# Ordering of the per-block indirect accumulate DMAs in the expert combine phase (GpSimd `add_rows`, semaphores `added`)

A Trainium2 kernel in raw Bass, reviewed for correctness before it was run.

## The reference

~~~python
import numpy as np
import jax
import jax.numpy as jnp
def _softmax(x, axis=-1):
    return jax.nn.softmax(x, axis=axis)
def _gelu(x):
    return jax.nn.gelu(x, approximate=True)
def _silu(x):
    return jax.nn.silu(x)
def _sigmoid(x):
    return jax.nn.sigmoid(x)
def _layernorm(x, axis=-1, eps=1e-05):
    m = jnp.mean(x, axis=axis, keepdims=True)
    v = jnp.var(x, axis=axis, keepdims=True)
    return (x - m) / jnp.sqrt(v + eps)
def _scatter_add(tgt, idx, src, axis=0):
    return tgt.at[idx].add(src)
def _segment_sum(src, seg, n):
    return jax.ops.segment_sum(src, seg, n)
kernel_name = 'mk_seq_postln_d1_jaxref_r8_d91f28'
def setup_inputs(seed: int=0):
    np.random.seed(seed)
    _w = jnp.asarray
    def _L0_attn_setup():
        import jax, jax.numpy as jnp
        import numpy as np
        HIDDEN = 256
        HEADS = 16
        HEAD_DIM = HIDDEN // HEADS
        NEG = -10000000000.0
        key = jax.random.key(seed)
        k1, k2, k3 = jax.random.split(key, 3)
        x = jax.random.normal(k1, (2, 256, HIDDEN), dtype=jnp.float32)
        w_qkv = jax.random.normal(k2, (HIDDEN, 3 * HIDDEN), dtype=jnp.float32) / np.sqrt(HIDDEN)
        w_out = jax.random.normal(k3, (HIDDEN, HIDDEN), dtype=jnp.float32) / np.sqrt(HIDDEN)
        return {'x': x, 'w_qkv': w_qkv, 'w_out': w_out}
    _L0_attn_in = _L0_attn_setup()
    def _L0_ffn_setup():
        import jax, jax.numpy as jnp
        import numpy as np
        E = 16
        D = 256
        H = 176
        HS = 2 * 176
        TOP_K = 6
        ROUTE_SCALE = 1.0
        key = jax.random.key(seed)
        ks = jax.random.split(key, 16)
        s = 0.02
        return {'x': jax.random.normal(ks[0], (4, 128, D), dtype=jnp.float32), 'gate_w': jax.random.normal(ks[1], (E, D), dtype=jnp.float32) * s, 'gate_b': jax.random.normal(ks[2], (E,), dtype=jnp.float32) * s, 'w1': jax.random.normal(ks[3], (E, H, D), dtype=jnp.float32) * s, 'b1': jax.random.normal(ks[4], (E, H), dtype=jnp.float32) * s, 'w2': jax.random.normal(ks[5], (E, D, H), dtype=jnp.float32) * s, 'b2': jax.random.normal(ks[6], (E, D), dtype=jnp.float32) * s, 'w3': jax.random.normal(ks[7], (E, H, D), dtype=jnp.float32) * s, 'b3': jax.random.normal(ks[8], (E, H), dtype=jnp.float32) * s, 'ws1': jax.random.normal(ks[9], (HS, D), dtype=jnp.float32) * s, 'bs1': jax.random.normal(ks[10], (HS,), dtype=jnp.float32) * s, 'ws2': jax.random.normal(ks[11], (D, HS), dtype=jnp.float32) * s, 'bs2': jax.random.normal(ks[12], (D,), dtype=jnp.float32) * s, 'ws3': jax.random.normal(ks[13], (HS, D), dtype=jnp.float32) * s, 'bs3': jax.random.normal(ks[14], (HS,), dtype=jnp.float32) * s}
    _L0_ffn_in = _L0_ffn_setup()
    _d = {'L0_attn_x': _L0_attn_in['x'], 'L0_attn_w_qkv': _L0_attn_in['w_qkv'], 'L0_attn_w_out': _L0_attn_in['w_out'], 'L0_ffn_gate_w': _L0_ffn_in['gate_w'], 'L0_ffn_gate_b': _L0_ffn_in['gate_b'], 'L0_ffn_w1': _L0_ffn_in['w1'], 'L0_ffn_b1': _L0_ffn_in['b1'], 'L0_ffn_w2': _L0_ffn_in['w2'], 'L0_ffn_b2': _L0_ffn_in['b2'], 'L0_ffn_w3': _L0_ffn_in['w3'], 'L0_ffn_b3': _L0_ffn_in['b3'], 'L0_ffn_ws1': _L0_ffn_in['ws1'], 'L0_ffn_bs1': _L0_ffn_in['bs1'], 'L0_ffn_ws2': _L0_ffn_in['ws2'], 'L0_ffn_bs2': _L0_ffn_in['bs2'], 'L0_ffn_ws3': _L0_ffn_in['ws3'], 'L0_ffn_bs3': _L0_ffn_in['bs3']}
    _x0 = _d['L0_attn_x']
    _d['L0_attn_x'] = jax.random.normal(jax.random.fold_in(jax.random.key(seed), 1), (8, 512, 256), dtype=_x0.dtype)
    del _x0
    return _d
def reference(L0_attn_x, L0_attn_w_qkv, L0_attn_w_out, L0_ffn_gate_w, L0_ffn_gate_b, L0_ffn_w1, L0_ffn_b1, L0_ffn_w2, L0_ffn_b2, L0_ffn_w3, L0_ffn_b3, L0_ffn_ws1, L0_ffn_bs1, L0_ffn_ws2, L0_ffn_bs2, L0_ffn_ws3, L0_ffn_bs3):
    def _L0_attn_ref(x, w_qkv, w_out):
        import jax, jax.numpy as jnp
        import numpy as np
        HIDDEN = 256
        HEADS = 16
        HEAD_DIM = HIDDEN // HEADS
        NEG = -10000000000.0
        b, s, _ = x.shape
        qkv = x @ w_qkv
        qkv = qkv.reshape(b, s, 3, HEADS, HEAD_DIM)
        q, k, v = (qkv[:, :, 0], qkv[:, :, 1], qkv[:, :, 2])
        scale = jnp.sqrt(jnp.float32(HEAD_DIM)).astype(x.dtype)
        q = q / scale
        scores = jnp.einsum('bqhd,bkhd->bhqk', q, k)
        causal_mask = jnp.arange(s)[:, None] >= jnp.arange(s)[None, :]
        scores = jnp.where(causal_mask[None, None], scores, NEG)
        attn = jax.nn.softmax(scores, axis=-1)
        out = jnp.einsum('bhqk,bkhd->bqhd', attn, v).reshape(b, s, HIDDEN)
        return out @ w_out
    def _L0_ffn_ref(x, gate_w, gate_b, w1, b1, w2, b2, w3, b3, ws1, bs1, ws2, bs2, ws3, bs3):
        import jax, jax.numpy as jnp
        import numpy as np
        E = 16
        D = 256
        H = 176
        HS = 2 * 176
        TOP_K = 6
        ROUTE_SCALE = 1.0
        shape = x.shape
        xf = x.reshape(-1, shape[-1])
        scores = xf @ gate_w.T
        probs = jax.nn.softmax(scores.astype(jnp.float32), axis=-1)
        biased = probs + gate_b
        _, idx = jax.lax.top_k(biased, TOP_K)
        weights = jnp.take_along_axis(probs, idx, axis=1) * ROUTE_SCALE
        weights = weights.astype(x.dtype)
        onehot = jax.nn.one_hot(idx, E, dtype=weights.dtype)
        cw = jnp.einsum('tk,tke->te', weights, onehot)
        def expert_step(y, params):
            W1, B1, W2, B2, W3, B3, c = params
            h = jax.nn.silu(xf @ W1.T + B1) * (xf @ W3.T + B3)
            out = h @ W2.T + B2
            return (y + c[:, None] * out, None)
        y0 = jnp.zeros_like(xf)
        y, _ = jax.lax.scan(expert_step, y0, (w1, b1, w2, b2, w3, b3, cw.T))
        z = jax.nn.silu(xf @ ws1.T + bs1) * (xf @ ws3.T + bs3) @ ws2.T + bs2
        return (y + z).reshape(shape)
    x = L0_attn_x
    x = _layernorm(x + _L0_attn_ref(x, L0_attn_w_qkv, L0_attn_w_out), axis=-1)
    x = _layernorm(x + _L0_ffn_ref(x, L0_ffn_gate_w, L0_ffn_gate_b, L0_ffn_w1, L0_ffn_b1, L0_ffn_w2, L0_ffn_b2, L0_ffn_w3, L0_ffn_b3, L0_ffn_ws1, L0_ffn_bs1, L0_ffn_ws2, L0_ffn_bs2, L0_ffn_ws3, L0_ffn_bs3), axis=-1)
    return x
_drawn_inputs = setup_inputs
def setup_inputs(seed=0):
    import zlib
    import numpy as np
    out = dict(_drawn_inputs(seed))
    spreads = {}
    factors = {'L0_ffn_gate_w': 8.0,
     'L0_ffn_gate_b': 8.0,
     'L0_ffn_w1': 8.0,
     'L0_ffn_b1': 8.0,
     'L0_ffn_w2': 8.0,
     'L0_ffn_b2': 26.424,
     'L0_ffn_w3': 8.0,
     'L0_ffn_b3': 8.0,
     'L0_ffn_ws1': 2.863,
     'L0_ffn_bs1': 23.304,
     'L0_ffn_ws2': 2.816,
     'L0_ffn_bs2': 14.499,
     'L0_ffn_ws3': 2.832,
     'L0_ffn_bs3': 25.831}
    for name, (base, spread) in spreads.items():
        noise = np.random.default_rng([zlib.crc32(name.encode()), seed]).standard_normal(out[name].shape)
        drawn = base * np.exp(spread * noise) if base else spread * noise
        out[name] = jnp.asarray(drawn.astype(out[name].dtype))
    for name, factor in factors.items():
        out[name] = (out[name] * factor).astype(out[name].dtype)
    return out
~~~

## The kernel before

This version passed the check below.

Parts that the change does not touch are left out, as marked.

~~~python
from contextlib import ExitStack
import numpy as np
import concourse.bass as bass
from concourse import mybir
P = 128
B, S, D = 8, 512, 256
HEADS, HD = 16, 16
E, H, HS, TOP_K = 16, 176, 352, 6
KD = D // P
QT = S // P
GH = 4
NG = HEADS // GH
SUBS = 8
STACK = 6 * HD
SHIFT_ROWS = 3
Q_BLOCKS = (0, 0, 0, 1, 1, 2)
K_BLOCKS = (0, 1, 2, 0, 1, 0)
FILLS = 11
T_ALL = B * S
PAY = 276
ID_COL = D + E
CAP = T_ALL + P
UNUSED_ROW = E * CAP
BLOCKS = 208
UNROLL = 8
HK = H // 2
UP, W2_AT = 2 * H, 4 * H
W_COLS = W2_AT + 2 * D
W_E = 2 * W_COLS
BIAS_AT, BIAS_K, DOWN_K = 96, 98, 100
ST = 3
HALF = 2
HT_TOK = HALF * P
HALVES = T_ALL // HT_TOK
HC1 = 10
T1 = ST * HC1
T_SH = ST * HALVES
EPS = 1e-5
MASKED = -1e30
TAKEN = -3.0e38
TWO_ONES = float(np.array([0x3F803F80], np.uint32).view(np.float32)[0])
ABOVE_ALL = 3.3e38
PROB_FILLS = [(kt, (2 * pair + i,)) for kt in (0, 1) for pair in range(2) for i in range(2)] + [
    (kt, (2 * pair, 2 * pair + 1)) for kt in (2, 3) for pair in range(2)]
PROB_FILLS_OF_SUB = [(0, 1), (2, 3), (4, 5), (6, 7), (8,), (9,), (10,), (11,)]
SF = len(PROB_FILLS)
ST_BANKS, SM_BANKS = 2, 3
assert SF % ST_BANKS == 0
SCORE_FILLS = (
    [(3, (h,)) for h in range(4)] + [(2, (h,)) for h in range(4)] + [(1, (0, 1)), (1, (2, 3)), (0, (0, 1, 2, 3))]
)
FILLS_OF_SUB = [
# ... lines 53 to 57 left out
MISC = {
# ... lines 59 to 63 left out
REST_AT = {(0, 2): 0, (0, 3): 1, (0, 6): 2, (0, 7): 3}
PARTS_AT = {(0, 3): 0, (0, 4): 1, (0, 7): 2, (1, 0): 3}
SUM_AT = {(1, 4): 0, (1, 6): 1}
STATS_AT = {(1, 5): 0, (1, 6): 1}
INVERSE_AT = (1, 7)
NORMALIZE_AT = {(2, 1): 0, (2, 2): 1}
ROUTE_AT = {(3, 1): 0, (3, 2): 1, (3, 4): 2, (3, 5): 3, (3, 6): 4}
SOFTMAX_AT = (3, 2)
SHIFT_AT = {(0, 3): 0, (0, 5): 1, (1, 3): 0, (1, 4): 1, (2, 2): 0, (2, 3): 1, (3, 1): 0, (3, 3): 1}
SPLIT_X_AT, LOW_X_AT = (3, 1), (3, 3)
ATTEND_AT = {1: 1, 2: 2, 3: 3}
READ_AT, ROWS_AT, RECIP_AT, NORM_AT, ATTEND_FIRST_AT = 3, 5, 5, 6, 7
PE_ORDER = [
# ... lines 77 to 81 left out
MAXIMA_AHEAD = [
# ... lines 83 to 87 left out
PROBS_AHEAD = [
# ... lines 89 to 93 left out
NEXT_BATCH = ("q0", "k0", "q1", "k1", "v0", "v1")
QK = NEXT_BATCH[:4]
BATCH_BEFORE = ("t0", "t1", "p0", "p1", "x0", "x1", "r", "d")
PROLOGUE = ["q0", "k0", "q1", "k1", "v0", "v1", "m"]
EPILOGUE = list(BATCH_BEFORE)
WARM_UP = 9
SCATTERS_AT = {(0, 1): 1, (0, 4): 1, (0, 6): 1}
# ... lines 101 to 103 left out
SCATTERS_LAST = {(0, s): 1 for s in (1, 2, 3, 4, 5, 6)}
# ... lines 105 to 107 left out
RANK_AT = (0, 0)
ROWS_TILE = 1
FIRST_W_AT = {(0, 4): 0, (1, 0): 1, (1, 4): 2, (2, 0): 3, (2, 6): 4, (3, 2): 5}
EPILOGUE_AT = {2: ("t0", "t1"), 4: ("p0", "p1"), 6: ("x0", "x1"), 8: ("r",), 10: ("d",)}
NORMALIZE_TILE, SOFTMAX_TILE, STORE_X1_TILE, RANK_TILE = 5, 9, 8, 10
SCATTERS_UP_TO_INVERSE = 9
TABLE_TILES = (11, 12, 14)
W_ITEMS = ST + E
W_ORDER = (0, 1, 14, 2, 3, 4, 5, 6, 7, 8, 9, 10, 11, 12, 13, 15)
W_ITEM_AT = {2: 6, 4: 7, 6: 8, 9: 9, 12: 10, 14: 11, 16: 12, 18: 13, 20: 14}
W_LOAD_AT = {13: 12, 15: 13, 17: 14}
W_FRONT, W_ON_SP = max(W_ITEM_AT.values()) + 1, min(W_LOAD_AT.values())
LATE_W = W_ITEMS - W_FRONT
LATE_TURNS = 2
LATE_W_AT = {4 * m + 2 + half: (m, half) for m in range(LATE_W) for half in range(2)}
LATE_LOAD_AT = {4 * m + 3: m for m in range(LATE_W)}
LATE_CHECK = 4
assert all((e - (E - TOP_K)) * T_ALL >= P * UNROLL * (LATE_TURNS + 1) for e in W_ORDER[W_FRONT - ST:])
AFTER_SCORES, AFTER_ATTEND, AFTER_ROUTER, AFTER_RANK, AFTER_TABLES, AFTER_SCATTER = 2, 5, 9, 12, 13, 15
FINAL_ORDER = (10, 0, 1, 11, 2, 3, 12, 4, 5, 13, 6, 7, 14, 8, 9, 15)
FINAL_FROM = DVE_LOW_UP_TO = T1 + 6
SPLIT_FIRST_X1_AT = (3, 4)
CLEARED, CONSTS = 10, 15
# ... lines 131 to 141 left out
MISC_FIRST = [k for k in MISC if has(0, k[0], MISC[k])]
# ... lines 143 to 151 left out
FILLS_BEFORE_EPILOGUE = (
# ... lines 153 to 157 left out
def postln_layer(nc, xT, x, wqk, wv, wo, gw, gb, ws, we, b13, b2s, out):
    fp32, f32r, bf16 = mybir.dt.float32, mybir.dt.float32r, mybir.dt.bfloat16
    i32, u32 = mybir.dt.int32, mybir.dt.uint32
    ALU, ACT, AX = mybir.AluOpType, mybir.ActivationFunctionType, mybir.AxisListType
# ... lines 162 to 164 left out
    def sem(name):
        return ctx.enter_context(nc.semaphore(name))
    def sb(name, shape, dt=fp32, where=ctx):
        return where.enter_context(nc.sbuf_tensor(name, shape, dt))
    def sa(name, shape, dt=fp32):
        return sb(name, shape, dt, phase_a)
    with ctx:
        x1_d = nc.dram_tensor("x1_d", (T_ALL + P, D), fp32).ap()
        z_d = nc.dram_tensor("z_d", (T_ALL + P, D), fp32).ap()
        x1T_d = nc.dram_tensor("x1T_d", (B, P, KD, S), fp32).ap()
        xs_d = nc.dram_tensor("xs_d", (E * CAP + P, PAY), fp32).ap()
# ... lines 176 to 198 left out
        XT = [sa(f"xT_{n}", [P, KD, S], f32r) for n in ("hi", "lo")]
        WQK = [sa(f"wqk_{n}", [P, KD, 4, P], f32r) for n in ("hi", "lo")]
        WV = [sa(f"wv_{n}", [P, KD, D], f32r) for n in ("hi", "lo")]
# ... lines 202 to 214 left out
        WO = [sa(f"wo_{n}", [P, KD, D], f32r) for n in ("hi", "lo")]
        GW = sa("gw_hi_lo", [P, KD, 2 * E], f32r)
# ... lines 217 to 273 left out
        W = [w_shared[:, :, n] for n in range(2)]
# ... lines 275 to 290 left out
        psum = ctx.enter_context(nc.psum_tensor("psum", [P, 8, S], fp32))
# ... lines 292 to 296 left out
        PROLOGUE_BANKS = [psum[:, n, :] for n in (2, 0, 1, 3, 6, 7)]
# ... lines 298 to 386 left out
        y_out = sem("y_out")
        added = [sem(f"added{n}") for n in range(2)]
        fin_loaded = [sem(f"fin_loaded{n}") for n in range(HALVES)]
        fin_sum = sem("fin_sum")
# ... lines 391 to 400 left out
        LAST = B - 1
        STEPS_R = 11
        STORED = 32
        SCATTERS = QT * TOP_K
        TABLE_STEPS = 11
        RANKED = 3
# ... lines 407 to 429 left out
        def _(sp):
# ... lines 431 to 588 left out
            for n in range(2):
                sp.wait_ge(added[n], 16 * (BLOCKS // 2))
            for i in FINAL_ORDER:
                load_final(i)
# ... lines 593 to 596 left out
        def _(pe):
# ... lines 598 to 721 left out
            def iteration(b, par):
                whole = isinstance(b, int)
                for g in range(NG):
                    G = 4 * b + g
# ... lines 726 to 904 left out
        def _(act):
# ... lines 906 to 941 left out
            def misc_stage(b, g, stage, no, misc=None):
# ... lines 943 to 963 left out
                elif stage == "m":
                    G = 4 * b + (g + 1)
# ... lines 966 to 997 left out
            def iteration(b, par):
                whole = isinstance(b, int)
                for g in range(NG):
                    G = 4 * b + g
# ... lines 1002 to 1070 left out
            def weigh(j0, k, early):
                act.wait_ge(y_full, j0 + (k + 1))
                act.wait_ge(combine_done, j0 + (k + 1))
                if not (early and k < 4):
                    act.wait_ge(added[k % 2], 8 * j0 + 16 * (k // 2 - 1))
                elif k == 0:
                    for n in range(2):
# ... lines 1078 to 1185 left out
        def _(dve):
# ... lines 1187 to 1370 left out
            def iteration(b, par):
                whole = isinstance(b, int)
                for g in range(NG):
                    G = 4 * b + g
# ... lines 1375 to 1522 left out
                cols = slice(W2_AT * half, W_COLS if half else W2_AT)
                dve.wait_ge(late_w_hi, 2 * m + half + 1)
                nc.vector.tensor_tensor(w_all[:, e, 1, cols], late_raw[:, cols], w_all[:, e, 0, cols].bitcast(fp32),
                                        ALU.subtract).then_inc(late_w_lo, 1)
            def blocks(j0, first, last):
                for k in range(UNROLL):
                    if not (first and k < 2):
                        low_h(*moved(j0, k - 2))
                    if not (last and k == UNROLL - 1):
                        low_x(*moved(j0, k + 1), first)
                        weights_of(*moved(j0, k + 1))
                    block_hide(j0, k)
                    if isinstance(j0, int) and j0 + k in LATE_W_AT:
                        split_late_w(*LATE_W_AT[j0 + k])
            def final_stats(m):
                i = FINAL_ORDER[m]
                dve.wait_ge(fin_sum, m + 1)
                if i >= HC1:
                    dve.wait_ge(down_done, ST * (i + 1))
                    nc.vector.tensor_tensor(fin_x[i][:], y_ps[i % 2].rearrange("p (q d) -> p q d", q=HALF), fin_x[i][:],
                                            ALU.add).then_inc(z_done, 1)
                    dve.wait_ge(z_done, i + 1)
                for q in range(HALF):
                    last = nc.vector.bn_stats(fin_stats[:, m, q, :], fin_x[i][:, q, :])
                last.then_inc(fin_stats_done, 1)
                dve.wait_ge(fin_stats_done, m + 1)
                settle(dve, passed_dve)
                for q in range(HALF):
                    last = nc.vector.bn_aggr(fin_mv[:, m, q, :], fin_stats[:, m, q, :])
                last.then_inc(fin_mv_done, 1)
                if m % 2:
                    two = slice(m - 1, m + 1)
                    dve.wait_ge(fin_mv_done, m + 1)
                    nc.vector.tensor_scalar(fin_var[:, two, :], fin_mv[:, two, :, 1], EPS, None, ALU.add).then_inc(
                        fin_var_done, 1)
            def final_shift(k):
                two = slice(2 * k, 2 * k + 2)
                dve.wait_ge(fin_rstd_done, k + 1)
                nc.vector.scalar_tensor_tensor(fin_shift[:, two, :], fin_mv[:, two, :, 0], -1.0, fin_rstd[:, two, :],
                                               ALU.mult, ALU.mult).then_inc(fin_shift_done, 1)
            def low_t(stage):
                no, k = epilogue_fill(stage), int(stage[1])
                dve.wait_ge(misc_free[no[0]], no[1])
                nc.vector.tensor_tensor(t_lo[:, k, :], t_raw[:, k, :], t_hi[:, k, :].bitcast(fp32),
                                        ALU.subtract).then_inc(t_lo_done, 1)
            for T in range(T1):
                for stage in EPILOGUE_AT.get(T - 1, ()):
                    if stage[0] in "tx":
                        low_t(stage)
                hide(T)
                if T >= 1:
                    low(T - 1)
                if split_x1_of(T) is not None:
                    low_x1(split_x1_of(T))
                if T in W_ITEM_AT:
                    split_w(W_ITEM_AT[T])
                if T >= 5 and (T - 5) % ST == 0:
                    shared_out((T - 5) // ST)
                epilogue(T)
            low(T1 - 1)
            shared_out(HC1 - 1)
            low_x(0, 0, True)
            weights_of(0, 0)
            by_blocks(dve, blocks)
            end = BLOCKS - UNROLL
            low_h(end, UNROLL - 2)
            hide(T1)
            low_h(end, UNROLL - 1)
            hide(T1 + 1)
            low(T1)
            low_x1(HC1 + 1)
            for T in range(T1 + 2, FINAL_FROM + HALVES):
                if T < T_SH:
                    hide(T)
                if T - 1 < DVE_LOW_UP_TO:
                    low(T - 1)
                if T < T_SH and split_x1_of(T) is not None:
                    low_x1(split_x1_of(T))
                m = T - FINAL_FROM
                if m >= 3 and m % 2:
                    final_shift((m - 3) // 2)
                if m >= 0:
                    final_stats(m)
            final_shift(HALVES // 2 - 1)
        @block.gpsimd
        def _(pool):
            def mask(G, kt):
                pool.wait_ge(exp_done, SF * G + (4, 8, 10, 12)[kt])
                settle(pool, passed_pool)
                diag = probs[kt][:, :, 0:P]
                nc.gpsimd.affine_select(out=diag, in_=diag, pattern=[[0, GH], [1, P]], compare_op=ALU.is_ge,
                                        fill=0.0, base=0, channel_multiplier=-1).then_inc(mask_done, 1)
            def split_x(nb):
                pool.wait_ge(xT_hi_done, nb + 1)
                nc.gpsimd.tensor_tensor(XT[1][:], xT_raw[:], XT[0][:].bitcast(fp32), ALU.subtract).then_inc(
                    xT_lo_done, 1)
            def misc_stage(b, g, stage, no):
                t = b - 1
                if stage[0] in "tx":
                    k = int(stage[1])
                    pool.wait_ge(misc_free[no[0]], no[1])
                    nc.gpsimd.tensor_tensor(t_lo[:, k, :], t_raw[:, k, :], t_hi[:, k, :].bitcast(fp32),
                                            ALU.subtract).then_inc(t_lo_done, 1)
            def last_part(nb, tile):
                part, half = parts[tile % 2], tile // 2
                pool.wait_ge(part_m_done, 4 * nb + (tile + 1))
                nc.gpsimd.tensor_tensor(part[2][:, half, :], rest[:, tile % 2, :], part[1][:, half, :],
                                        ALU.subtract).then_inc(part_l_done, 1)
            def inverse_std(ready, step, c):
                tiles = slice(0, QT)
                pool.wait_ge(ready, 4 * c + 4)
                settle(pool, passed_pool)
                nc.gpsimd.tensor_scalar(var_eps[:, tiles], mean_var[:, tiles, 1], EPS, None, ALU.add).then_inc(
                    step, 1)
                pool.wait_ge(step, 2 * c + 1)
                nc.gpsimd.tensor_tensor(rstd[:, tiles], var_eps[:, tiles], half_neg[:, tiles], ALU.pow).then_inc(
                    step, 1)
            def iteration(b, par):
                whole = isinstance(b, int)
                for g in range(NG):
                    G = 4 * b + g
                    for s in range(SUBS):
                        if (g, s) == INVERSE_AT and not (whole and b == 0):
                            inverse_std(ln_step, rstd_step, b - 1)
                        if s % 2:
                            mask(G, s // 2)
                        stage = MISC.get((g, s))
                        if stage and has(b, g, stage):
                            misc_stage(b, g, stage, fill_no(b, (g, s)))
                        if (g, s) in PARTS_AT and not (whole and b == LAST):
                            last_part(b + 1, PARTS_AT[g, s])
                        scatters = SCATTERS_LAST if b == LAST else SCATTERS_AT
                        if (g, s) in scatters and not (whole and b < 2):
                            done = sum(scatters[k] for k in scatters if k < (g, s))
                            for n in range(done, done + scatters[g, s]):
                                scatter(b - 2, par, n)
            def scatter(t, tp, n):
                if n == 0:
                    pool.wait_ge(index_done, t + 1)
                    settle(pool, passed_pool)
                nc.gpsimd.indirect_dma_start(
                    out=xs_d[:, :], out_offset=bass.IndirectOffsetOnAxis(ap=index[tp][:, n:n + 1], axis=0),
                    in_=x1p[tp][:, n // TOP_K, :], in_offset=None).then_inc(scattered[tp], 16)
            nc.gpsimd.memset(ident[:], 0.0).then_inc(cleared, 1)
            nc.gpsimd.memset(ident_bf[:], 0.0).then_inc(cleared, 1)
            nc.gpsimd.memset(causal[:], 0.0).then_inc(cleared, 1)
            nc.gpsimd.memset(half_neg[:], -0.5)
            for n in range(2):
                nc.gpsimd.memset(values[n][:, :, :, HD:32], 0.0).then_inc(cleared, 1)
            nc.gpsimd.memset(before[:], 1.0).then_inc(cleared, 1)
            nc.gpsimd.memset(pad_block[:], 0.0).then_inc(cleared, 1)
            for n in range(2):
                nc.gpsimd.memset(x1p[n][:, :, ID_COL:PAY], 0.0).then_inc(cleared, 1)
            pool.wait_ge(cleared, CLEARED)
            for m in (ident, ident_bf):
                nc.gpsimd.affine_select(out=m[:], in_=m[:], pattern=[[-1, P]], compare_op=ALU.not_equal, fill=1.0,
                                        base=0, channel_multiplier=1).then_inc(consts, 1)
            nc.gpsimd.affine_select(out=causal[:], in_=causal[:], pattern=[[-1, P]], compare_op=ALU.is_ge,
                                    fill=MASKED, base=0, channel_multiplier=1).then_inc(consts, 1)
            for n in range(2):
                nc.gpsimd.memset(values[n][:, :, :, HD:HD + 1], 1.0).then_inc(consts, 1)
            nc.gpsimd.affine_select(out=before[:], in_=before[:], pattern=[[1, P]], compare_op=ALU.is_gt, fill=0.0,
                                    base=0, channel_multiplier=-1).then_inc(consts, 1)
            nc.gpsimd.iota(pad_block[:, ID_COL:ID_COL + 1].bitcast(i32), pattern=[[1, 1]], base=T_ALL,
                           channel_multiplier=1).then_inc(consts, 1)
            for n in range(2):
                nc.gpsimd.iota(x1p[n][:, :, ID_COL:ID_COL + 1].bitcast(i32), pattern=[[P, QT]], base=n * S,
                               channel_multiplier=1).then_inc(consts, 1)
            nc.gpsimd.iota(carry[:], pattern=[[CAP, E]], base=1, channel_multiplier=0,
                           allow_small_or_imprecise_dtypes=True).then_inc(consts, 1)
            nc.gpsimd.iota(step[:], pattern=[[CAP, E], [P, T_ALL // P]], base=1, channel_multiplier=0,
                           allow_small_or_imprecise_dtypes=True).then_inc(consts, 1)
            nc.gpsimd.iota(block_no[:], pattern=[[P, 2]], base=0, channel_multiplier=1,
                           allow_small_or_imprecise_dtypes=True).then_inc(consts, 1)
            nc.gpsimd.iota(expert_no[:], pattern=[[1, E]], base=0, channel_multiplier=0,
                           allow_small_or_imprecise_dtypes=True).then_inc(consts, 1)
            for tile in range(4):
                last_part(0, tile)
            split_x(1)
            for b in range(B):
                iteration(b, b % 2)
            def low(T):
                pool.wait_ge(h_hi_done, T + 1)
                nc.gpsimd.tensor_tensor(h_lo[T % 2][:], hidden[T % 2][:], h_hi[T % 2][:].bitcast(fp32),
                                        ALU.subtract).then_inc(h_lo_done, 1)
            def bias_rows():
                pool.wait_ge(wt_lo, W_FRONT)
                for n in range(2):
                    pool.wait_ge(scattered[n], 16 * SCATTERS * (B // 2))
                for n in range(2):
                    nc.gpsimd.memset(hb_hi[n][P // 2:P, KD - 1, :].bitcast(fp32), 0.0).then_inc(cleared, 1)
                pool.wait_ge(cleared, CLEARED + 2)
                for n in range(2):
                    ones_at = hb_hi[n][BIAS_AT:P, KD - 1, :]
                    nc.gpsimd.affine_select(out=ones_at, in_=ones_at.bitcast(fp32), pattern=[[0, P]],
                                            compare_op=ALU.is_ge, fill=1.0, base=1,
                                            channel_multiplier=-1).then_inc(hb_ones, 1)
            def add_rows(j0, k, early):
                pool.wait_ge(y_out, j0 + (k + 1))
                if not (early and k < 2):
                    pool.wait_ge(added[k % 2], 8 * j0 + 16 * (k // 2))
                elif k == 0:
                    for n in range(2):
                        pool.wait_ge(z_stored[n], 16 * (HC1 // 2))
                    pool.wait_ge(z_set, 32)
                else:
                    pool.wait_ge(x1_stored, STORED * (B + 1))
                settle(pool, passed_pool)
                nc.gpsimd.indirect_dma_start(
                    out=(x1_d, z_d)[k % 2][:, :], out_offset=bass.IndirectOffsetOnAxis(ap=tokens[:, k:k + 1], axis=0),
                    in_=y_sb[k % 4][:], in_offset=None, compute_op=ALU.add).then_inc(added[k % 2], 16)
            def blocks(j0, first, last):
                for k in range(UNROLL):
                    add_rows(j0, k, first)
            def final_sum(m):
                i = FINAL_ORDER[m]
                pool.wait_ge(fin_loaded[i], 32)
                nc.gpsimd.tensor_tensor(fin_x[i][:], fin_x[i][:], fin_z[i][:], ALU.add).then_inc(fin_sum, 1)
            for n in range(SCATTERS):
                if n == SCATTERS_UP_TO_INVERSE:
                    inverse_std(ln_step, rstd_step, LAST)
                scatter(LAST - 1, 1 - LAST % 2, n)
            for n in range(SCATTERS):
                scatter(LAST, LAST % 2, n)
            bias_rows()
            by_blocks(pool, blocks)
            def final_inverse(k):
                two = slice(2 * k, 2 * k + 2)
                pool.wait_ge(fin_var_done, k + 1)
                nc.gpsimd.tensor_tensor(fin_rstd[:, two, :], fin_var[:, two, :],
                                        half_neg[:].rearrange("p (m q) -> p m q", q=HALF), ALU.pow).then_inc(
                    fin_rstd_done, 1)
            for T in range(DVE_LOW_UP_TO, FINAL_FROM + HALVES):
                m = T - FINAL_FROM
                if T < T_SH:
                    low(T)
                if m == 0:
                    final_sum(0)
                    final_sum(1)
                if m >= 2 and m % 2 == 0:
                    final_inverse((m - 2) // 2)
                if m + 2 < HALVES:
                    final_sum(m + 2)
            final_inverse(HALVES // 2 - 1)
def laid_out(i):
    f = {k: np.asarray(v) for k, v in i.items()}
    x = f["L0_attn_x"]
    wqkv = f["L0_attn_w_qkv"].reshape(KD, P, 3, 2, HEADS // 2, HD)
    wqk = wqkv[:, :, 0:2].transpose(1, 0, 3, 2, 5, 4).reshape(P, KD * 4 * P)
    wv = f["L0_attn_w_qkv"].reshape(KD, P, 3, D)[:, :, 2].transpose(1, 0, 2).reshape(P, KD * D)
    ws = np.zeros((ST, P, 6, P), np.float32)
    b13 = np.zeros((P, 2, ST), np.float32)
    padded = np.zeros((ST * P, D), np.float32)
    for n, (w, bias) in enumerate((("L0_ffn_ws1", "L0_ffn_bs1"), ("L0_ffn_ws3", "L0_ffn_bs3"))):
        padded[0:HS] = f[w]
        ws[:, :, 2 * n:2 * n + 2, :] = padded.reshape(ST, P, KD, P).transpose(0, 3, 2, 1)
        column = np.zeros(ST * P, np.float32)
        column[0:HS] = f[bias]
        b13[:, n, :] = column.reshape(ST, P).T
    padded[0:HS] = f["L0_ffn_ws2"].T
    ws[:, :, 4:6, :] = padded.reshape(ST, P, KD, P)
    we = np.zeros((E, P, W_COLS), np.float32)
    for n, name in enumerate(("L0_ffn_w1", "L0_ffn_w3")):
        w = f[name].transpose(0, 2, 1).reshape(E, KD, P, H)
        for k in range(KD):
            we[:, :, k * UP + n * H:k * UP + n * H + H] = w[:, k]
    w2 = f["L0_ffn_w2"].transpose(0, 2, 1).reshape(E, KD, HK, D)
    for k in range(KD):
        we[:, 0:HK, W2_AT + k * D:W2_AT + k * D + D] = w2[:, k]
    for row in range(2):
        we[:, BIAS_AT + row, W2_AT:W2_AT + H] = f["L0_ffn_b1"]
        we[:, BIAS_AT + row, W2_AT + H:W2_AT + UP] = f["L0_ffn_b3"]
        we[:, BIAS_AT + 2 + row, W2_AT + D:W_COLS] = f["L0_ffn_b2"]
    return {
        "xT": np.concatenate([x, x[:1]]).reshape(B + 1, S, KD, P).transpose(0, 3, 2, 1),
        "x": x.reshape(B, QT, P, D).transpose(0, 2, 1, 3),
        "wqk": wqk,
        "wv": wv,
        "wo": f["L0_attn_w_out"].reshape(KD, P, D).transpose(1, 0, 2).reshape(P, KD * D),
        "gw": f["L0_ffn_gate_w"].T.reshape(KD, P, E).transpose(1, 0, 2),
        "gb": np.broadcast_to(f["L0_ffn_gate_b"], (P, E)),
        "ws": ws,
        "we": we,
        "b13": b13,
        "b2s": np.broadcast_to(f["L0_ffn_bs2"], (P, D)),
    }
def kernel(**inputs):
    import concourse.bacc as bacc
    from concourse.bass_utils import run_bass_kernel_spmd as run
    nc = bacc.Bacc("TRN2", target_bir_lowering=False, num_devices=1)
    arrays, args = {}, {}
    for name, a in laid_out(inputs).items():
        a = np.ascontiguousarray(a)
        arrays[f"in_{name}"] = a
        args[name] = nc.dram_tensor(f"in_{name}", a.shape, mybir.dt.from_np(a.dtype), kind="ExternalInput").ap()
    args["out"] = nc.dram_tensor("out_0", (B, P, QT, D), mybir.dt.float32, kind="ExternalOutput").ap()
    postln_layer(nc, **args)
    got = run(nc, [arrays], core_ids=[0]).results[0]["out_0"]
    return np.ascontiguousarray(got.transpose(0, 2, 1, 3)).reshape(B, S, D)
~~~

## The change

The combine phase adds each expert block's 128 weighted rows into DRAM with an indirect accumulate DMA, even blocks into `x1_d` and odd blocks into `z_d`. The change lets the GpSimd queue issue a block's accumulate as soon as its `y_out` tick arrives, without first waiting for the previous accumulate into the same tensor. The first two blocks keep their start-up waits. Reuse of the four `y_sb` buffers stays governed by ScalarE's wait on `added` in `weigh`.

~~~diff
--- before.py
+++ after.py
@@ -1719,9 +1719,9 @@
                                             channel_multiplier=-1).then_inc(hb_ones, 1)
             def add_rows(j0, k, early):
                 pool.wait_ge(y_out, j0 + (k + 1))
                 if not (early and k < 2):
-                    pool.wait_ge(added[k % 2], 8 * j0 + 16 * (k // 2))
+                    pass
                 elif k == 0:
                     for n in range(2):
                         pool.wait_ge(z_stored[n], 16 * (HC1 // 2))
                     pool.wait_ge(z_set, 32)
~~~

## The check

The check is the build for the chip, then a run in the instruction-level simulator with its race detector on. The run must end, and the outputs must be finite and agree with the reference within bounds. The ways it can end:

A. it passes
B. a data race: two accesses to the same memory (SBUF, PSUM or DRAM) that nothing orders, a PSUM bank conflict among them
C. a semaphore race: a wait that different increments can meet, or an increment or clear that is not ordered with a wait and can change what the wait sees
D. deadlock or hang: instructions wait on each other for ever, whether the build finds the cycle, the simulator stops, or the run times out
E. NaN or inf turns up in an output or on the way
F. wrong values: finite, but they differ from the reference by more than the check allows
G. a read of memory that was never written or still holds another tile's data, or an access out of bounds
H. the build refuses the kernel: no space, an operand or instruction that the hardware rules do not allow, or a check of the builder such as low-precision accumulation
I. the chip stops the program with an error

## The review, before the run

**What the removed wait did.** For block j = j0 + k, `pool.wait_ge(added[k % 2], 8 * j0 + 16 * (k // 2))` asked for 16 × (the number of earlier blocks of the same parity). So accumulate j was issued only after accumulate j-2 had fully landed. It kept at most one DMA in flight per tensor and per semaphore.

**What still orders the accumulates.** Pool waits for `y_out >= j+1`, which follows ScalarE's `weigh(j)`. That waits for `8 * j0 + 16 * (k // 2 - 1)`, meaning accumulates through j-4, and for blocks 0 to 3 it does not wait for an earlier accumulate at all. Nothing visible orders accumulate j after accumulate j-2. Both sit on the GpSimd queue, but the Trainium skill (DMA: Bandwidth & Descriptors) says two DMAs through one queue are not ordered by it, and only the full completion count orders them.

**Semaphore `added[n]`.** Take even blocks. Add 0 and add 2 each give 16 to `added[0]`, and add 2 needs only `y_out >= 3`, so both can be in flight. The first steady wait in `weigh` is k = 4 at j0 = 0, asking `added[0] >= 16`, and it means "add 0 has finished reading `y_sb[0]`". Sixteen can now come from add 0, from add 2, or from a mixture of their per-engine increments. Before the change add 2 was issued only after 16 had been reached, so the value had one meaning. The same holds for `added[1]` at k = 5 and for every later trip. The Trainium skill's DMA page describes this case, two in-flight DMAs sharing one semaphore. This is the place that deserves the least trust.

**`y_sb[k % 4]`.** Add j-4 reads the buffer and `weigh(j)` rewrites it. The only visible guard is that ambiguous wait, so the write-after-read protection is lost too.

**`x1_d` and `z_d` rows.** An accumulate reads and then writes its destination, so unordered adds on a shared row lose an addend. Token ids ascend within an expert, so blocks 0 and 2 are disjoint if both belong to expert 0. Real overlap at distance two needs a short expert, or pad rows `T_ALL + p`. The 24576 routed rows need at most 207 blocks, so at least one of the 208 is unused. With two or more unused blocks of one parity, pad rows are hit by consecutive adds of that parity. A DRAM race is therefore possible, but probably later than the semaphore fault at block 4. If the detector took the whole `[:, :]` destination it would fire at add 2. The 24 unguarded scatters per tile into `xs_d[:, :]` passed before, which argues that it does not.

**Numerics.** Lost adds would mostly land on pad rows, and otherwise only on tokens shared by neighbouring short experts. Wrong values would be a later symptom.

**Checked and found safe.**
- The start-up waits for k = 0 (`z_stored`, `z_set`) and k = 1 (`x1_stored`) are kept. Later adds follow them in Pool program order.
- SP's final `added[n] >= 16 * (BLOCKS // 2)` is 1664, the sum of all 104 increments per parity, so it is unambiguous.
- `scattered[tp]` also has many DMAs in flight, but the visible wait on it, in `bias_rows`, asks for a full total.
- Removing a wait adds no deadlock. All increments still happen.
- Shapes, dtypes, space and instruction legality are unchanged. `pass` is valid Python and `settle` still runs.
- No new unwritten read is created.

**Could it pass?** Only if the detector treats DMAs of one queue as completing in order. The code keeps one `fin_loaded` semaphore per half and two for the adds, which suggests it does not.

A 0.11, B 0.29, C 0.52, D 0.01, E 0.01, F 0.04, G 0.01, H 0.005, I 0.005

Forecast: C

## The result

The version failed with a semaphore race.

~~~text
SemaphoreRace: Activation (I-11071) waits for semaphore $198 added0 >= 16, which can be met by Pool (I-15309) (incremented it to 16) and also by Pool (I-15320) (incremented it to 32): on hardware the wait may pass after either.
~~~

## The repair

A later version passed the same check. Against the failing version:

~~~diff
--- before.py
+++ after.py
@@ -1714,19 +1714,19 @@
                 pool.wait_ge(cleared, CLEARED + 2)
                 for n in range(2):
                     ones_at = hb_hi[n][BIAS_AT:P, KD - 1, :]
                     nc.gpsimd.affine_select(out=ones_at, in_=ones_at.bitcast(fp32), pattern=[[0, P]],
                                             compare_op=ALU.is_ge, fill=1.0, base=1,
                                             channel_multiplier=-1).then_inc(hb_ones, 1)
             def add_rows(j0, k, early):
                 pool.wait_ge(y_out, j0 + (k + 1))
                 if not (early and k < 2):
-                    pass
+                    pool.wait_ge(added[k % 2], 8 * j0 + 16 * (k // 2))
                 elif k == 0:
                     for n in range(2):
                         pool.wait_ge(z_stored[n], 16 * (HC1 // 2))
                     pool.wait_ge(z_set, 32)
                 else:
                     pool.wait_ge(x1_stored, STORED * (B + 1))
                 settle(pool, passed_pool)
                 nc.gpsimd.indirect_dma_start(
                     out=(x1_d, z_d)[k % 2][:, :], out_offset=bass.IndirectOffsetOnAxis(ap=tokens[:, k:k + 1], axis=0),
@@ -1739,19 +1739,20 @@
                 pool.wait_ge(fin_loaded[i], 32)
                 nc.gpsimd.tensor_tensor(fin_x[i][:], fin_x[i][:], fin_z[i][:], ALU.add).then_inc(fin_sum, 1)
             for n in range(SCATTERS):
                 if n == SCATTERS_UP_TO_INVERSE:
                     inverse_std(ln_step, rstd_step, LAST)
                 scatter(LAST - 1, 1 - LAST % 2, n)
             for n in range(SCATTERS):
                 scatter(LAST, LAST % 2, n)
             bias_rows()
-            by_blocks(pool, blocks)
+            for j0 in range(0, BLOCKS, UNROLL):
+                blocks(j0, j0 == 0, j0 + UNROLL >= BLOCKS)
             def final_inverse(k):
                 two = slice(2 * k, 2 * k + 2)
                 pool.wait_ge(fin_var_done, k + 1)
                 nc.gpsimd.tensor_tensor(fin_rstd[:, two, :], fin_var[:, two, :],
                                         half_neg[:].rearrange("p (m q) -> p m q", q=HALF), ALU.pow).then_inc(
                     fin_rstd_done, 1)
             for T in range(DVE_LOW_UP_TO, FINAL_FROM + HALVES):
                 m = T - FINAL_FROM
                 if T < T_SH:
~~~

## Which parts matter

Each of these was run through the same check:

- only the part of the repair at lines 1723 to 1723 (from `pass`) of the failing version: passed the check
- only the part of the repair at lines 1748 to 1748 (from `by_blocks(pool, blocks)`) of the failing version: failed with a semaphore race, as before

## Why

**The fault.** In `add_rows`, the line `pool.wait_ge(added[k % 2], 8 * j0 + 16 * (k // 2))` became `pass`. That line had asked, before the accumulate of block j0 + k, for 16 times the number of earlier blocks of the same parity. With it, at most one accumulate per `added` semaphore was in flight. Without it, Pool issues each accumulate after the first two as soon as `pool.wait_ge(y_out, j0 + (k + 1))` and `settle` let it.

**How the message arises.** The waiter is ScalarE in `weigh`, at `act.wait_ge(added[k % 2], 8 * j0 + 16 * (k // 2 - 1))`. For semaphore `added[0]` k is even. The threshold 16 then needs 8 * j0 + 16 * (k // 2 - 1) = 16, which gives j0 = 0 and k = 4. The odd twin is k = 5 on `added[1]`.

Every accumulate ends in `.then_inc(added[k % 2], 16)`. The first even one, k = 0 of the first trip, brings `added[0]` to 16. The second, k = 2, brings it to 32. These are the two Pool increments in the message, I-15309 and I-15320.

The accumulate of block 2 needs `y_out >= 3`, which does not depend on the `weigh` of block 4. Nothing orders it behind the completion of the accumulate of block 0 either. So when ScalarE tests for 16, both may be in flight, and the wait can pass after either. The wait is meant to say that the accumulate of block 0 is done. Once a second DMA may feed the count, 16 no longer says that.

**What the restored wait does.** With the line back, the accumulate of block 2 is issued only after `added[0] >= 16`. At that moment only block 0's accumulate can have contributed, so 16 has one meaning. By the same count, the accumulate of block j is issued only after 16 * (j // 2) has been reached, which is the total of all earlier ones of its parity. Later waits of `weigh` are then unambiguous too. This is a cure, because it puts a real order between the DMAs. It also restores the order between consecutive accumulates into `x1_d`, and between those into `z_d`.

**Which part matters.** The runs decide this. Restoring the wait alone passed the check. Replacing `by_blocks(pool, blocks)` by the Python loop over `range(0, BLOCKS, UNROLL)` alone failed with the same kind of race. That second edit has nothing to do with the fault.

**What is not settled.** The tool message names one fault, so it does not show whether a data race on `y_sb`, `x1_d` or `z_d` would have been reported next, or whether the output values would have been wrong. The end of the body of `weigh` is left out. That it rewrites `y_sb[k % 4]` after this wait is inferred from the k // 2 - 1 offset, which points to block j - 4, and from the four buffers.

## On a chip

It can do harm on a chip: the Trainium skill (DMA: Bandwidth & Descriptors) says two DMAs in flight on one semaphore can fill a count with each other's per-engine increments, so ScalarE could go on while the accumulate of block 0 is still in flight, and, if `weigh` rewrites that buffer as inferred, spoil rows of `y_sb[0]`. The same page says unordered accumulates to the same bytes can lose additions, which would matter only where two blocks of one parity share destination rows. No run on a chip is shown.

## The review in hindsight

The forecast was right, and it named the mechanism the tool reported. The deciding step was "add 2 needs only `y_out >= 3`, so both can be in flight", joined to the count "The first steady wait in `weigh` is k = 4 at j0 = 0, asking `added[0] >= 16`". Together they predicted the waiter, the semaphore, the threshold and both increments.

Ranking the semaphore fault above the data race was also well reasoned. It argued that a shared row at distance two needs a short expert or pad rows, while the ambiguous wait comes already at block 4. It treated the detector's view of the whole `[:, :]` destination as an inference from the earlier scatters, which is all the code supports. One slip does not touch the argument: the 24 scatters it counts "per tile" are `SCATTERS = QT * TOP_K`, which is per batch of four 128-row tiles.

## What to carry to other kernels

When a wait in front of a DMA is removed, list every wait on the semaphore that this DMA increments, not only the buffer the removed wait seemed to protect. For each intermediate threshold, ask whether a second DMA on the same semaphore can be in flight before that threshold is reached. If it can, and the threshold is less than the full total of all that can be in flight by then, the count no longer tells which DMA has finished, even when both are issued from one queue; keep the issue-side wait, wait for that full total, or give each in-flight slot its own semaphore, as the same DMA page advises. Separate semaphores make the counts clear but do not order the DMAs, so check as well whether two of them, such as these accumulates, can write the same bytes; if they can, make the later one wait for the earlier one's full count before it is issued.
